# A change to a kernel

A Trainium2 kernel in raw Bass for eight cores. Each change is traced through the code before it is run; then its result is given, and at the end why.

## The inputs

From the reference program:

~~~python
kernel_name = 'mk_sandwich_d1_jaxref_4096_87aedc'
def setup_inputs(seed: int = 0):
    np.random.seed(seed)
    _w = jnp.asarray
    def _L0_attn_setup():
        import jax, jax.numpy as jnp
        import numpy as np
        BLOCK_H = 32
        BLOCK_W = 32
        N_FEAT = 4096
        K_FEAT = 4096
        key = jax.random.key(seed)
        k1, k2, k3 = jax.random.split(key, 3)
        data = jax.random.normal(k1, (4, 1024, K_FEAT), dtype=jnp.float32)
        weight = jax.random.normal(k2, (N_FEAT, K_FEAT), dtype=jnp.float32) * 0.02
        nb, kb = (N_FEAT // BLOCK_H, K_FEAT // BLOCK_W)
        block_pattern = jax.random.randint(k3, (nb, kb), 0, 2, dtype=jnp.int32)
        mask = jnp.repeat(jnp.repeat(block_pattern, BLOCK_H, axis=0), BLOCK_W, axis=1)
        return {'data': data, 'weight': weight, 'mask': mask}
    _L0_attn_in = _L0_attn_setup()
    def _L0_ffn_setup():
        import jax, jax.numpy as jnp
        import numpy as np
        N_EXPERTS = 28
        TOP_K = 2
        RANK = 8
        LORA_ALPHA = 16
        SCALING = LORA_ALPHA / RANK
        TEMP = 1.0
        key = jax.random.key(seed)
        ks = jax.random.split(key, 5)
        B, S, D_IN, D_OUT = (4, 2048, 4096, 4096)
        x = jax.random.normal(ks[0], (B, S, D_IN), dtype=jnp.float32)
        base_W = jax.random.normal(ks[1], (D_OUT, D_IN), dtype=jnp.float32) * (1.0 / np.sqrt(D_IN))
        gate_W = jax.random.normal(ks[2], (N_EXPERTS, D_IN), dtype=jnp.float32) * (1.0 / np.sqrt(D_IN))
        lora_A = jax.random.normal(ks[3], (N_EXPERTS, RANK, D_IN), dtype=jnp.float32) * (1.0 / np.sqrt(D_IN))
        lora_B = jax.random.normal(ks[4], (N_EXPERTS, D_OUT, RANK), dtype=jnp.float32) * 0.01
        return {'x': x, 'base_W': base_W, 'gate_W': gate_W, 'lora_A': lora_A, 'lora_B': lora_B}
    _L0_ffn_in = _L0_ffn_setup()
    _d = {
        "L0_attn_data": _L0_attn_in["data"],
        "L0_attn_weight": _L0_attn_in["weight"],
        "L0_attn_mask": _L0_attn_in["mask"],
        "L0_ffn_base_W": _L0_ffn_in["base_W"],
        "L0_ffn_gate_W": _L0_ffn_in["gate_W"],
        "L0_ffn_lora_A": _L0_ffn_in["lora_A"],
        "L0_ffn_lora_B": _L0_ffn_in["lora_B"],
    }
    _x0 = _d["L0_attn_data"]
    _d["L0_attn_data"] = jax.random.normal(jax.random.fold_in(jax.random.key(seed), 1), (1, 16384, 4096), dtype=_x0.dtype)
    del _x0
    return _d
~~~

## The kernel

This version passes the check below. Parts that the changes do not touch are left out, as marked.

~~~python
import numpy as np
import ml_dtypes
import concourse.bass as bass
import concourse.mybir as mybir
from concourse.bass_utils import run_bass_kernel_spmd
F32 = mybir.dt.float32
BF16 = mybir.dt.bfloat16
I32 = mybir.dt.int32
AF = mybir.ActivationFunctionType
ALU = mybir.AluOpType
AX = mybir.AxisListType
NEG_BIG = -1e30
EPS = 1e-5
RSQRT_SEED = 1597463007.0
D = 4096
T = 2048
NT = 16
KC = 32
SW = 512
NW = 256
NE = 28
R = 8
ER = NE * R
AGW = ER + NE
SCALING = 2.0
SLOT = 16 * SW
G0 = list(range(0, 8))
G1 = list(range(8, 16))
ALL = G0 + G1
BANKS = 8
NARROW = 4
C0W = NW + 2
class Job:
    def __init__(self, n0, nw, col, pieces, tiles, sub=4):
        self.n0 = n0
        self.nw = nw
        self.col = col
        self.pieces = pieces
        self.tiles = tiles
        self.subs = [tiles[i:i + sub] for i in range(0, len(tiles), sub)]
# ... lines 41 to 63 left out
JA, AG_ITEM, JB = jobs()
LAST_ITEM = JB[-2].pieces[1][0]
MISC_SLOT = 3
LAST_SLOT = 4
def places():
    last_misc = JA[8].pieces[0][0]
    slot_of = [MISC_SLOT, 0, 1, 2]
    for item in range(NARROW, LAST_ITEM):
        if item <= last_misc:
            slot_of.append([MISC_SLOT, 0, 1, 2][(item - NARROW) % 4])
        else:
            ages = {w: max(i for i in range(item) if slot_of[i] == w) for w in range(3)}
            slot_of.append(min(ages, key=ages.get))
    slot_of.append(LAST_SLOT)
    assert slot_of[last_misc] == MISC_SLOT
# ... lines 79 to 84 left out
PLACE, LAST_MISC = places()
PACE = {2: (7, 11), 3: (7, 15), 4: (6, 11), 5: (6, 15), 6: (5, 11), 7: (5, 15)}
NCA = 10
NCB = 8
FIRST = """k0 0.0 n0 1.0 n1 2.0 3.0 n2 0.1 4.0 n3 1.1 5.0 n4 2.1 6.0 n5 3.1 7.0 n6 4.1 8.0
# ... lines 90 to 93 left out
BEHIND = ({1: [0], 2: [1], 3: [2], 4: [3], 5: [4], 6: [5], 7: [6, 7]},
          {3: [8], 4: [9], 5: [10], 6: [11, 12], 7: [13], 8: [14], 9: [15]})
def steps():
# ... lines 97 to 110 left out
    for job in JA[9:]:
        for sub in job.subs[-2:]:
            yield "a", job, sub
            for t in BEHIND[0].get(n, []):
                yield "th", None, [t]
            n += 1
# ... lines 117 to 119 left out
    for job in JB[:8]:
        for sub in job.subs[:2]:
            if job is JB[0]:
                yield "tg", None, sub
            yield "b", job, sub
            for t in BEHIND[1].get(n, []):
                yield "th", None, [t]
            n += 1
# ... lines 128 to 141 left out
def narrow(job):
    return job.nw < SW
def direct(job):
    return job in JB[-2:]
# ... lines 146 to 156 left out
        for kind, job, tiles in steps():
            if kind == "cw":
                self.unit_free.append([("cv", 1)])
            elif kind == "mn":
                self.unit_free.append([("cd", tiles[0] + 1)])
            elif kind == "th":
                for _ in range(4):
                    ev += 1
                    self.unit_free.append([("ev", ev)])
                self.rows_done[kind, tiles[0]] = ev
            elif kind == "tg":
                ev += 1
                self.unit_free.append([("ev", ev)])
                for t in tiles:
                    self.rows_done[kind, t] = ev
            elif kind == "h":
                hu += 1
                self.unit_free.append([("hu", hu)])
                if tiles[0] in (G0[-1], G1[-1]):
                    self.item_free[AG_ITEM[job]] = ("hs", hu)
            else:
                for t in tiles:
                    ev += 1
                    m += 1
                    self.unit_free.append([("ev", ev)])
                    if job is JA[0]:
                        self.unit_free[-1].append(("xs", t + 1))
                    self.out_of[kind, job.n0, t] = ev
                    st += 1
                    if not direct(job):
                        self.store_of[kind, t] = st - 1
                    self.sub_done[kind, t] = ev
                    self.mm_of[kind, job.n0, t] = m
                if tiles[-1] == job.tiles[-1]:
                    if len(job.pieces) == 2:
                        first += 1
                        self.item_free[job.pieces[0][0]] = ("ra", first)
                    self.item_free[job.pieces[-1][0]] = ("mm", m)
                    self.jobs_out[kind, job.n0, tiles[-1]] = m
CNT = Count()
def units_of(what, of=None):
    out, n = {}, 0
    for kind, job, tiles in steps():
        if kind == what and (of is None or job is of):
            out[tiles[0]] = n
        n += (4 if kind == "th" else
              1 if kind in ("tg", "cw", "mn") else len(tiles))
    return out
MEAN_UNIT = units_of("mn")
CW_UNIT = units_of("cw")[0]
FIRST_UNIT = units_of("a", JA[0])
SQUARES = {121: [0, 1], 122: [2, 3], 123: [4], 124: [5], 125: [6, 7], 126: [8],
           127: [9], 128: [10, 11, 12, 13], 131: [14, 15], 132: [16, 17], 133:
           [18, 19], 135: [20], 136: [21], 137: [22], 138: [23], 139: [24],
           140: [25], 141: [26, 27], 142: [28], 143: [29], 157: [32], 158:
           [33], 159: [34], 160: [35], 161: [36], 162: [37], 163: [38], 164:
           [39], 165: [40], 166: [41], 167: [42], 168: [43], 169: [44], 170:
           [45], 171: [46], 172: [47], 173: [48], 174: [49], 175: [50], 176:
           [51], 177: [52], 178: [53], 179: [54], 180: [55], 181: [56], 182:
           [57], 183: [58], 184: [59], 185: [60], 186: [61], 187: [62], 188:
           [63]}
SQUARES_TH = {2: [30, 31]}
def host_layouts(W, mask, baseW, gateW, loraA, loraB):
    f = np.float32
    wp = W.reshape(8, SW, 128, 32).transpose(0, 2, 3, 1)
    wt0 = np.ones((128, KC, C0W), dtype=f)
    wt0[:, :, 0:NW] = wp[0][:, :, 0:NW]
    wtn = np.stack([wp[j // 2][:, :, j % 2 * NW:(j % 2 + 1) * NW]
                    for j in range(1, NARROW)])
    wtw = wp[2:].reshape(6, 128, 2, 16, SW).transpose(0, 2, 1, 3, 4)
    mk = mask.reshape(8, 16, 32, 128, 32).transpose(0, 3, 1, 2, 4)
    bw = baseW.reshape(8, SW, 2, 16, 128).transpose(0, 2, 4, 3, 1)
    agf = np.concatenate([loraA.reshape(ER, D).T, gateW.T], axis=1)
    ag = agf.reshape(KC, 128, AGW).transpose(1, 0, 2)
    lbf = np.zeros((256, D), dtype=f)
    lbf[:ER] = loraB.transpose(0, 2, 1).reshape(ER, D)
    lb = lbf.reshape(2, 128, 8, SW).transpose(2, 1, 0, 3)
    idm = np.asarray(np.eye(128).astype(ml_dtypes.bfloat16))
    c = np.ascontiguousarray
    return dict(wt0=wt0.reshape(128, KC * C0W),
                wtn=c(wtn, dtype=f).reshape(NARROW - 1, 128, 32 * NW),
                wtw=c(wtw, dtype=f).reshape(6, 2, 128, 16 * SW),
                mk=c(mk, dtype=np.int32).reshape(8, 128, 16 * 1024),
                bw=c(bw, dtype=f).reshape(8, 2, 128, 16 * SW),
                ag=c(ag, dtype=f).reshape(128, KC * AGW),
                lb=c(lb, dtype=f).reshape(8, 128, 2 * SW),
                id=idm)
def build(nc, io):
    x_ap, xp_ap, y_ap = io["x"], io["xp"], io["y"]
    wt0, wtn, wtw, mk, bw = io["wt0"], io["wtn"], io["wtw"], io["mk"], io["bw"]
    ag, lb, id_ap = io["ag"], io["lb"], io["id"]
    stg = {"a": nc.dram_tensor("stga", [NT, 128, D], BF16).ap(),
           "b": nc.dram_tensor("stgb", [NT, 128, D], BF16).ap()}
    x1s = nc.dram_tensor("x1s", [NT, 128, D], BF16).ap()
    from contextlib import ExitStack
    st_ = ExitStack()
    sb = lambda name, shape, dt: st_.enter_context(nc.sbuf_tensor(name, shape, dt))
    sem = lambda name: st_.enter_context(nc.semaphore(name))
    pair = lambda n: [sem(n + "0"), sem(n + "1")]
    xT = sb("xT", [128, NT * D], BF16)
    ring = sb("ring", [128, 3 * SLOT], BF16)
    misc = sb("misc", [128, 12288], BF16)
    evs = sb("evs", [128, 2 * 1024], BF16)
    reg = sb("reg", [128, 4096], BF16)
    ident = sb("ident", [128, 128], BF16)
    ones = sb("ones", [128, 128], BF16)
    diag = misc[:, 12032:12288]
    junk = sb("junk", [128, 1024], BF16)
    acol = sb("acol", [128, NT * NCA], F32)
    qcol = sb("qcol", [128, NT * NCA], F32)
    bm = sb("bm", [128, 128], F32)
    msum = sb("msum", [128, 128], F32)
    bst = sb("bst", [128, 48], F32)
    sst = sb("sst", [128, 640], F32)
    ps = [st_.enter_context(nc.psum_tensor(f"ps{i}", [128, 512], F32))
          for i in range(BANKS)]
    off = {}
    cur = 0
    for name, n in (("mv", 4), ("v1", 4), ("hv", 4), ("t4", 4), ("xs", NT),
                    ("nm0", NT), ("xv", 4 * NT), ("vy", 4), ("rr", 4), ("asum", 4), ("qsum", 4), ("mu", 4),
                    ("mrA", NT), ("fr", 1), ("rB", NT),
                    ("mrB", NT), ("lg", 4 * NE), ("m8", 32), ("i1", 8),
                    ("i2", 8), ("z1", NE), ("z2", NE), ("k1", 4 * NE),
                    ("k2", 4 * NE)):
        off[name] = cur
        cur += n
    assert cur <= 640
    gx = sb("gx", [128, 36], F32)
    goff = {"d": 0, "e": 4, "o": 8, "p1": 12, "p2": 16, "t": 20, "c1": 24,
            "c2": 28, "t3": 32}
    def S(name, i=0, n=1):
        return sst[:, off[name] + i:off[name] + i + n]
    def G(name, i=0, n=1):
        return gx[:, goff[name] + i:goff[name] + i + n]
    def slot(t):
        return xT[:, t * D:(t + 1) * D]
    def lhsT(t, k):
        return xT[:, t * D + k * 128:t * D + (k + 1) * 128]
    def slot3(t):
        return slot(t).rearrange("p (k z) -> p k z", k=KC, z=128)
    def wslot(item, n=SLOT):
        where = PLACE[item][0]
        if item == 0:
            return misc[:, 0:KC * C0W]
        if where == LAST_SLOT:
            return xT[:, 6 * D:8 * D]
        if where == MISC_SLOT:
            return misc[:, 0:n]
        return ring[:, where * SLOT:where * SLOT + n]
    def quarters():
        used, last, out = [0] * 6, {}, []
        for n in range(4 * NT):
            b = n % 6 if n < 32 else (n - 32) % 5
            out.append((b, used[b], last.get(b)))
            used[b] += 1
            last[b] = n
        return out
    XR = quarters()
    hfb = misc[:, 10240:12288]
    def xr(n):
        b = XR[n][0]
        return misc[:, b * 2048:(b + 1) * 2048].bitcast(F32)
    def mpiece(q):
        if q < 8:
            return xT[:, 8 * D + q * 2048:8 * D + (q + 1) * 2048]
        return reg[:, (q % 2) * 2048:(q % 2 + 1) * 2048]
    wsum = reg[:, 0:1024].bitcast(F32)
    whi = reg[:, 1024:1280]
    wlo = reg[:, 1280:1536]
    cwb = reg[:, 2048:2560].bitcast(F32)
    def hbt(g):
        return reg[:, 0:2048] if g == 0 else misc[:, 0:2048]
    def lbt(j):
        return reg[:, 2048 + (j % 2) * 1024:2048 + (j % 2 + 1) * 1024]
    def fz(t):
        return slot(2 * (t % 3))
    def fx(t):
        return slot(2 * (t % 3) + 1)
    def out_buffers():
        used, out = [0] * 4, []
        for n in range(2 * NT):
            t, q = n // 2, n % 2
            b = q if t < 8 else 2 + t % 2 if q == 0 else t % 2
            out.append((b, used[b]))
            used[b] += 1
        return out
    OUT = out_buffers()
    def fo(n):
        b = OUT[n][0]
        z = misc[:, 2048 + 4096 * b:2048 + 4096 * (b + 1)] if b < 2 else slot(n // 2)
        return z.bitcast(F32)
    s_w = [sem(f"s_w{i}") for i in range(5)]; s_wa = sem("s_wa")
    s_n = [sem(f"s_n{i}") for i in range(NARROW)]
    s_m = pair("s_m"); s_lb = pair("s_lb")
    s_x = [sem(f"s_x{i}") for i in range(NT)]
    s_me = [sem(f"s_me{i}") for i in range(8)]
    s_st = [sem(f"s_st{i}") for i in range(4)]; s_id = sem("s_id")
    s_y = [sem(f"s_y{i}") for i in range(2)]
    s_xr = [sem(f"s_xr{i}") for i in range(6)]
    s_x1w = pair("s_x1w"); c_tg = sem("c_tg")
    s_z = [sem(f"s_z{i}") for i in range(3)]
    s_fx = [sem(f"s_fx{i}") for i in range(3)]
    s_out = [sem(f"s_out{i}") for i in range(4)]
    c_fr = sem("c_fr"); c_fa = sem("c_fa")
    c_tp = sem("c_tp"); c_mm = sem("c_mm"); c_hs = sem("c_hs")
    c_ra = sem("c_ra"); c_ev = sem("c_ev"); c_hu = sem("c_hu")
    c_on = sem("c_on"); c_xs = sem("c_xs"); c_dg = sem("c_dg"); c_mn = sem("c_mn")
    c_cd = sem("c_cd"); c_ws = sem("c_ws"); c_cw = sem("c_cw"); c_cv = sem("c_cv")
    c_nm = sem("c_nm"); c_xv = sem("c_xv"); c_mr = sem("c_mr")
    c_ma = sem("c_ma")
    c_wm = sem("c_wm"); c_v = sem("c_v"); c_x1 = sem("c_x1")
    c_h = sem("c_h"); c_d = sem("c_d")
    c_e = sem("c_e"); c_y = sem("c_y")
    free_sem = {"cv": c_cv, "cd": c_cd, "xs": c_xs, "ev": c_ev, "hu": c_hu, "hs": c_hs, "ra": c_ra, "mm": c_mm}
    def wait_bank(eng, u):
        if u >= BANKS:
            for what, n in CNT.unit_free[u - BANKS]:
                eng.wait_ge(free_sem[what], n)
    def wait_store(eng, d):
        for e in range(max(d - 3, 0), d + 1):
            eng.wait_ge(s_st[e % 4], 16 * (e // 4 + 1))
    def wait_use(eng, pr, n):
        eng.wait_ge(pr[n % 2], 16 * (n // 2 + 1))
    NPIECE = 64
    def wait_mask(eng, q):
        if 4 <= q < 12:
            eng.wait_ge(c_ma, 2 * (q - 3))
        else:
            eng.wait_ge(c_mr, q + 1 if q < 4 else q - 7)
    with nc.Block() as block:
        @block.gpsimd
        def _(g):
            def mask_of(q0, n):
                for q in range(q0, q0 + n):
                    if q in (8, 9):
                        g.wait_ge(c_wm, 1)
                    if q >= 10:
                        wait_mask(g, q - 2)
                    g.dma_start(mpiece(q), mk[q // 8][:, (q % 8) * 2048:
                                                      (q % 8 + 1) * 2048]
                                ).then_inc(s_me[q] if q < 8 else s_m[q % 2], 16)
            def token_rows(t):
                if 8 <= t < 12:
                    wait_mask(g, 2 * (t - 8) + 1)
                for h in range(2):
                    z = slice(2048 * h, 2048 * (h + 1))
                    g.dma_start(slot(t)[:, z], xp_ap[t * 128:(t + 1) * 128, z]
                                ).then_inc(s_x[t], 16)
            def columns(c):
                g.dma_start(wslot(c), wtn[c - 1]).then_inc(s_n[c], 16)
            def weights(item, dst, src):
                where, before, _ = PLACE[item]
                if item == LAST_ITEM:
                    g.wait_ge(c_mm, CNT.mm_of["b", JB[7].n0, G0[-1]])
                elif before is not None:
                    what, n = CNT.item_free[before]
                    g.wait_ge(free_sem[what], n)
                g.dma_start(dst, src).then_inc(s_w[where], 16)
            def a_piece(job, h):
                item = job.pieces[h][0]
                weights(item, wslot(item), wtw[job.n0 // SW - 2][h])
            def low_rank(j):
                if j >= 2:
                    before = JB[j - 2]
                    g.wait_ge(c_mm, CNT.jobs_out["b", before.n0,
                                                 before.tiles[-1]])
                else:
                    wait_mask(g, NPIECE - 1)
                g.dma_start(lbt(j), lb[JB[j].n0 // SW]).then_inc(s_lb[j % 2], 16)
            def b_piece(j, h):
                item = JB[j].pieces[h][0]
                weights(item, wslot(item), bw[JB[j].n0 // SW][h])
            def b_job(j):
                low_rank(j)
                b_piece(j, 0)
                b_piece(j, 1)
            def first_half(h):
                z = slice(16 * h * C0W, 16 * (h + 1) * C0W)
                g.dma_start(wslot(0)[:, z], wt0[:, z]).then_inc(s_n[0] if h else s_wa, 16)
            mask_of(0, 4)
            first_half(0)
            first_half(1)
            token_rows(0)
            token_rows(1)
            mask_of(4, 4)
            columns(1)
            for t in range(2, NT - 2):
                token_rows(t)
            mask_of(8, 2)
            token_rows(NT - 2)
            token_rows(NT - 1)
            mask_of(10, 2)
            columns(2)
            mask_of(12, 4)
            columns(3)
            mask_of(16, 8)
            a_piece(JA[4], 0)
            a_piece(JA[4], 1)
            mask_of(24, 8)
            a_piece(JA[5], 0)
            made = 32
            for j in range(5, len(JA)):
                if made < NPIECE:
                    mask_of(made, 8)
                    made += 8
                a_piece(JA[j], 1)
                if j + 1 < len(JA):
                    a_piece(JA[j + 1], 0)
            weights(AG_ITEM[0], wslot(AG_ITEM[0], KC * AGW), ag)
            for j in range(7):
                b_job(j)
            weights(AG_ITEM[1], wslot(AG_ITEM[1], KC * AGW), ag)
            n = len(JB)
            for j in range(7, n - 2):
                b_job(j)
            b_piece(n - 2, 1)
            low_rank(n - 2)
            b_piece(n - 2, 0)
            b_piece(n - 1, 0)
            low_rank(n - 1)
            b_piece(n - 1, 1)
        @block.sync
        def _(sy):
            sy.dma_start(ident[:], id_ap).then_inc(s_id, 16)
            def load_y(t):
                wait_store(sy, CNT.store_of["a", t])
                sy.dma_start(slot(t), stg["a"][t]).then_inc(s_y[t % 2], 16)
            def load_xr(t, c):
                n = t * 4 + c
                if n == 0:
                    what, m = CNT.item_free[LAST_MISC]
                    sy.wait_ge(free_sem[what], m)
                b, _, last = XR[n]
                if last is not None:
                    sy.wait_ge(c_x1, last + 1)
                sy.dma_start(xr(n), x_ap[t * 128:(t + 1) * 128,
                                         c * 1024:(c + 1) * 1024]
                             ).then_inc(s_xr[b], 16)
            def between(tiles, nbuf):
                end = 4 * (tiles[-1] + 1)
                def load_rows(n0, n1):
                    for n in range(n0, min(n1, end)):
                        load_xr(n // 4, n % 4)
                n = 4 * tiles[0] + nbuf
                load_rows(4 * tiles[0], n)
                load_y(tiles[0])
                load_y(tiles[1])
                for t in tiles:
                    load_rows(n, n + 3)
                    if t + 2 in tiles:
                        load_y(t + 2)
                    sy.wait_ge(c_x1, 4 * (t + 1))
                    sy.dma_start(x1s[t], slot(t)).then_inc(s_x1w[t % 2], 16)
                    load_rows(n + 3, n + 4)
                    n += 4
            between(G0, 6)
            between(G1, 5)
            def load_final(t):
                if t >= 3:
                    sy.wait_ge(c_y, 2 * (t - 2))
                if t in PACE:
                    sy.wait_ge(c_mm, CNT.mm_of["b", PACE[t][0] * SW, PACE[t][1]])
                if t == 0:
                    wait_store(sy, CNT.store_of["b", G0[-1]])
                c = 0 if t < 8 else 2 * SW
                sy.dma_start(fx(t), x1s[t]).then_inc(s_fx[t % 3], 16)
                wait_store(sy, CNT.store_of["b", t])
                sy.dma_start(fz(t)[:, c:], stg["b"][t][:, c:]
                             ).then_inc(s_z[t % 3], 16)
            for t in range(3):
                load_final(t)
            for t in range(NT):
                for q in range(2):
                    n = 2 * t + q
                    sy.wait_ge(c_y, n + 1)
                    sy.dma_start(y_ap[t * 128:(t + 1) * 128,
                                      q * 2048:(q + 1) * 2048],
                                 fo(n)).then_inc(s_out[OUT[n][0]], 16)
                if t + 3 < NT:
                    load_final(t + 3)
            for n in range(2 * NT - 4, 2 * NT):
                b, uses = OUT[n]
                sy.wait_ge(s_out[b], 16 * (uses + 1))
        @block.tensor
        def _(pe):
            u = 0
            hs = 0
            seen = set()
            def bank(n):
                return ps[n % BANKS]
            def piece_ready(kind, item):
                if item in seen:
                    return
                seen.add(item)
                if kind == "a":
                    pe.wait_ge(c_wm, item + 1)
                else:
                    where, _, uses = PLACE[item]
                    pe.wait_ge(s_w[where], 16 * (uses + 1))
            def token_ready(kind, t):
                if (kind, t) in seen:
                    return
                seen.add((kind, t))
                if kind == "a0":
                    pe.wait_ge(s_x[t], 32)
                elif kind == "a":
                    pe.wait_ge(c_cd, t + 1)
                else:
                    pe.wait_ge(c_ev, CNT.rows_done["th", t])
            def turn_gated(n, tiles):
                pe.wait_ge(c_hu, tiles[-1] + 1)
                wait_bank(pe, n)
                for i, t in enumerate(tiles):
                    z8 = (t % 8) * 256
                    for c in range(2):
                        z = (c * 4 + i) * 128
                        ins = pe.transpose(
                            bank(n)[:].bitcast(BF16)[:, z:z + 128],
                            hfb[:, z8 + c * 128:z8 + (c + 1) * 128],
                            ident[:])
                ins.then_inc(c_tg, 1)
# ... lines 578 to 632 left out
                        piece_ready(kind, item)
                        w = wslot(item)
                        if last and gated:
                            turn_gated(*gated)
                            gated = None
                        for i, t in enumerate(tiles):
                            b = bank(u + i)
                            if h == 0:
                                token_ready("a0" if job is JA[0] else kind, t)
                                wait_bank(pe, u + i)
                            for k in range(k0, k1):
                                ins = pe.matmul(
                                    b[:, 0:ow], lhsT(t, k),
                                    w[:, (k - k0) * sw:(k - k0) * sw + ow],
                                    start=(k == 0),
                                    stop=(k == KC - 1 and not low))
                            if last and low:
                                wait_use(pe, s_lb, j)
                                if ("g", t) not in seen:
                                    seen.add(("g", t))
                                    pe.wait_ge(c_ev, CNT.rows_done["tg", t])
                                for c in range(2):
                                    z = c * 1024 + (t % 8) * 128
                                    ins = pe.matmul(
                                        b[:, 0:nw], hbt(t // 8)[:, z:z + 128],
                                        lbt(j)[:, c * SW:(c + 1) * SW],
                                        start=False, stop=(c == 1))
                            if last:
                                ins.then_inc(c_mm, 1)
                            elif tiles[-1] == job.tiles[-1] and t == tiles[-1]:
                                ins.then_inc(c_ra, 1)
                    u += len(tiles)
        @block.scalar
        def _(sc):
            u = 0
            tp = 0
            m = 0
            ev = 0
            def mask_sums(q):
                if q < 8:
                    sc.wait_ge(s_me[q], 16)
                else:
                    sc.wait_ge(s_m[q % 2], 16 * (q // 2 - 3))
                for b in range(2):
                    n = 2 * (q - 4) + b
                    if n:
                        sc.wait_ge(c_ma, n)
                    sc.activation(junk[:], mpiece(q)[:, 1024 * b:1024 * (b + 1)],
                                  AF.Copy, accum_out=msum[:, 2 * q + b:2 * q + b + 1]
                                  ).then_inc(c_ma, 1)
            def squares(n):
                b, uses, _ = XR[n]
                if n == 0:
                    sc.wait_ge(c_ma, 16)
                    sc.wait_ge(c_nm, 1)
                else:
                    sc.wait_ge(c_xv, n)
                sc.wait_ge(s_xr[b], 16 * (uses + 1))
                sc.activation(junk[:], xr(n), AF.Square, bias=S("nm0", n // 4),
                              accum_out=S("xv", n)).then_inc(c_xv, 1)
            def final(t):
                sc.wait_ge(c_fr, t - 7)
                sc.wait_ge(s_z[t % 3], 16 * (t // 3 + 1))
                sc.wait_ge(c_ev, CNT.sub_done["b", t])
                for q in range(2):
                    n = 2 * t + q
                    b, uses = OUT[n]
                    if uses:
                        sc.wait_ge(s_out[b], 16 * uses)
                    sc.activation(fo(n), fz(t)[:, 2048 * q:2048 * (q + 1)],
                                  AF.Identity, bias=S("mrB", t),
                                  scale=S("rB", t)).then_inc(c_fa, 1)
            tg = 0
            d = 0
            mask_sums(4)
            mask_sums(5)
            after = {1: [6, 7], CNT.mm_of["a", 0, 14]: [8], CNT.mm_of["a", 0, 15]: [9],
                     CNT.mm_of["a", NW, 13]: [10], CNT.mm_of["a", NW, 15]: [11]}
            for kind, job, tiles in steps():
                if kind == "tg":
                    tg += 1
                    sc.wait_ge(c_tg, tg)
                    z = (tiles[0] % 8) * 128
                    sc.activation(
                        hbt(tiles[0] // 8).rearrange("p (k z) -> p k z", k=2,
                                                     z=1024)[:, :, z:z + 512],
                        ps[u % BANKS][:].bitcast(BF16).rearrange(
                            "p (k z) -> p k z", k=2, z=512),
                        AF.Copy).then_inc(c_ev, 1)
                    ev += 1
                    u += 1
                elif kind in ("cw", "mn"):
                    u += 1
                elif kind == "th":
                    t = tiles[0]
                    for q in range(4):
                        tp += 1
                        sc.wait_ge(c_tp, tp)
                        sc.activation(slot(t)[:, q * 1024:(q + 1) * 1024],
                                      ps[u % BANKS][:].bitcast(BF16), AF.Copy
                                      ).then_inc(c_ev, 1)
                        ev += 1
                        u += 1
                    for n in SQUARES_TH.get(t, []):
                        squares(n)
                elif kind == "h":
                    t = tiles[0]
                    if t % 4 == 3:
                        sc.wait_ge(c_d, t // 4 + 1)
                        sc.activation(G("e", 0, 4), G("d", 0, 4), AF.Exp
                                      ).then_inc(c_e, 1)
                    u += 1
                else:
                    for t in tiles:
                        col = t * NCA + job.col
                        m += 1
                        sc.wait_ge(c_mm, m)
                        p = ps[u % BANKS][:, 0:job.nw]
                        if direct(job):
                            sc.wait_ge(c_y, 2 * (t - 2))
                            out = fz(t)[:, job.n0:job.n0 + job.nw]
                        else:
                            if d >= 4:
                                sc.wait_ge(s_st[d % 4], 16 * (d // 4))
                            e0 = (d % 4) * SW
                            out = evs[:, e0:e0 + job.nw]
                        sc.activation(out, p, AF.Copy,
                                      accum_out=acol[:, col:col + 1])
                        sc.activation(p, p, AF.Square,
                                      accum_out=qcol[:, col:col + 1]
                                      ).then_inc(c_ev, 1)
                        ev += 1
                        u += 1
                        if direct(job):
                            if job is JB[-2] and t > G1[1]:
                                final(t - 1)
                            if job is JB[-1] and t == G1[1]:
                                final(t - 1)
                            if job is JB[-1] and t == G1[-1]:
                                final(t)
                            continue
                        src = evs[:, e0:e0 + job.nw]
                        dst = stg[kind][t][:, job.n0:job.n0 + job.nw]
                        sc.wait_ge(c_ev, ev)
                        sc.dma_start(dst, src).then_inc(s_st[d % 4], 16)
                        d += 1
                        for q in after.get(m, []):
                            mask_sums(q)
                        for n in SQUARES.get(m, []):
                            squares(n)
        @block.vector
        def _(v):
            nv = {"n": 0}
            def vf(ins):
                ins.then_inc(c_v, 1)
                nv["n"] += 1
            def vw():
                v.wait_ge(c_v, nv["n"])
            def rsqrt(out, n):
                vw()
                vf(v.tensor_scalar(S("hv", 0, n), S("v1", 0, n), -0.5, None,
                                   ALU.mult))
                vf(v.tensor_scalar(out.bitcast(I32), S("v1", 0, n).bitcast(I32),
                                   -0.5, RSQRT_SEED, ALU.mult, ALU.add))
                for _ in range(3):
                    vw()
                    vf(v.tensor_tensor(S("t4", 0, n), out, out, ALU.mult))
                    vw()
                    vf(v.tensor_tensor(S("t4", 0, n), S("t4", 0, n),
                                       S("hv", 0, n), ALU.mult))
                    vw()
                    vf(v.scalar_tensor_tensor(out, S("t4", 0, n), 1.5, out,
                                              ALU.add, ALU.mult))
            def mask_of(q0, n):
                for q in range(q0, q0 + n):
                    if q < 8:
                        v.wait_ge(s_me[q], 16)
                    else:
                        v.wait_ge(s_m[q % 2], 16 * (q // 2 - 3))
                    v.tensor_reduce(msum[:, 2 * q:2 * q + 2],
                                    mpiece(q).rearrange("p (b z) -> p b z",
                                                        b=2, z=1024),
                                    AX.X, ALU.add).then_inc(c_mr, 1)
                mask_set(q0, n)
            def mask_set(q0, n):
                wait_mask(v, q0 + n - 1)
                vf(v.tensor_scalar(bm[:, 2 * q0:2 * (q0 + n)],
                                   msum[:, 2 * q0:2 * (q0 + n)], 0.0, None,
                                   ALU.is_gt))
            def masked(job, h):
                item, k0, k1 = job.pieces[h]
                w3 = wslot(item).rearrange("p (k n) -> p k n", k=k1 - k0,
                                           n=job.nw)
                where, _, uses = PLACE[item]
                vw()
                if narrow(job):
                    v.wait_ge(s_n[item], 16)
                else:
                    v.wait_ge(s_w[where], 16 * (uses + 1))
                for b in range(job.nw // 32):
                    c = job.n0 // 32 + b
# ... lines 834 to 838 left out
            def column_sums(h):
                s3 = wsum.rearrange("p (a n) -> p a n", a=2, n=NW)
                v.wait_ge(s_n[0] if h else s_wa, 16)
                for k in range(16 * h, 16 * h + 16, 2):
                    w2 = first[:, k:k + 2, 0:NW]
                    if k == 0:
                        continue
                    vw()
                    vf(v.tensor_tensor(s3, first[:, 0:2, 0:NW] if k == 2 else s3,
                                       w2, ALU.add))
# ... lines 849 to 865 left out
            def first_columns():
                for b in range(8):
                    w3 = first[:, :, b * 32:(b + 1) * 32]
                    ins = v.scalar_tensor_tensor(
                        w3, w3, bm[:, b:b + 1],
                        cwb[:, b * 32:(b + 1) * 32].unsqueeze(1).to_broadcast(
                            [128, KC, 32]), ALU.mult, ALU.add)
                ins.then_inc(c_wm, 1)
# ... lines 874 to 894 left out
                def cols(a):
                    return a[:, t0 * NCA:(t0 + n) * NCA].rearrange(
                        "p (t c) -> p t c", t=n, c=NCA)[:, :, 0:nc_]
                vf(v.tensor_reduce(S("asum", 0, n), cols(acol), AX.X, ALU.add))
                vf(v.tensor_reduce(S("qsum", 0, n), cols(qcol), AX.X, ALU.add))
                vw()
                vf(v.tensor_scalar(S("mu", 0, n), S("asum", 0, n), 1.0 / D,
                                   None, ALU.mult))
                vw()
                vf(v.tensor_tensor(S("t4", 0, n), S("mu", 0, n),
                                   S("mu", 0, n), ALU.mult))
                vw()
                vf(v.scalar_tensor_tensor(S("v1", 0, n), S("qsum", 0, n),
                                          1.0 / D, S("t4", 0, n), ALU.mult,
                                          ALU.subtract))
                vw()
                if kind == "a":
                    vf(v.tensor_scalar(S("vy", 0, n), S("v1", 0, n), 0.0, None,
                                       ALU.max))
                    vw()
                    return n
                vf(v.tensor_scalar(S("v1", 0, n), S("v1", 0, n), 0.0, EPS,
                                   ALU.max, ALU.add))
                rsqrt(S(rname, t0, n), n)
                vw()
                vf(v.scalar_tensor_tensor(S(mname, t0, n), S("mu", 0, n), -1.0,
                                          S(rname, t0, n), ALU.mult, ALU.mult))
                vw()
                return n
            def between(t):
                first_of = t in (G0[0], G1[0])
                rr = 2 * (t % 2)
                if t % 4 == 0:
                    out_stats("a", list(range(t, t + 4)), NCA, None, None)
                v.wait_ge(c_xv, 4 * (t + 1))
                vf(v.tensor_reduce(S("t4"), S("xv", 4 * t, 4), AX.X, ALU.add))
                if not first_of:
                    vf(v.tensor_scalar(S("v1", 1), S("mv", 2 * ((t - 1) % 2) + 1),
                                       EPS, None, ALU.add))
                vw()
                vf(v.tensor_scalar(S("t4"), S("t4"), EPS / D, EPS * EPS, ALU.mult,
                                   ALU.add))
                vw()
                vf(v.tensor_tensor(S("v1"), S("vy", t % 4), S("t4"), ALU.add))
                rsqrt(S("rr", rr, 1 if first_of else 2), 1 if first_of else 2)
                vw()
                vf(v.scalar_tensor_tensor(S("mrA", t), S("mu", t % 4), -1.0,
                                          S("rr", rr), ALU.mult, ALU.mult))
                vw()
                wait_use(v, s_y, t)
                y = slot(t)
                for c in range(4):
                    n = 4 * t + c
                    vf(v.tensor_scalar(xr(n), xr(n), S("mrA", t), None,
                                       ALU.add))
                    vw()
                    yc = y[:, 1024 * c:1024 * (c + 1)]
                    v.scalar_tensor_tensor(yc, yc, S("rr", rr), xr(n), ALU.mult,
                                           ALU.add).then_inc(c_x1, 1)
                    v.wait_ge(c_x1, n + 1)
                    for e in range(2):
                        vf(v.bn_stats(bst[:, 12 * c + 6 * e:12 * c + 6 * e + 6],
                                      yc[:, 512 * e:512 * (e + 1)]))
                vw()
                vf(v.bn_aggr(S("mv", 2 * (t % 2), 2), bst[:]))
                vw()
                if t in (G0[-1], G1[-1]):
                    vf(v.tensor_scalar(S("v1"), S("mv", 2 * (t % 2) + 1), EPS, None,
                                       ALU.add))
                    rsqrt(S("rr", 2 * ((t + 1) % 2) + 1), 1)
                    vw()
            def rows(t):
                wait_use(v, s_x1w, t)
                v.tensor_scalar(slot(t), slot(t), S("mv", 2 * (t % 2)),
                                S("rr", 2 * ((t + 1) % 2) + 1), ALU.subtract,
                                ALU.mult).then_inc(c_h, 1)
            hu = units_of("h")
            def gates(tiles):
                for i, t in enumerate(tiles):
                    p = ps[hu[t] % BANKS]
                    lg = S("lg", i * NE, NE)
                    v.wait_ge(c_hs, t + 1)
                    vf(v.tensor_copy(lg, p[:, ER:AGW]))
                    vw()
                    vf(v.max(out=S("m8", 8 * i, 8), in_=lg))
                    vw()
                    vf(v.tensor_copy(S("i1"), S("m8", 8 * i)))
                    vf(v.tensor_copy(S("i2", 0, 2), S("m8", 8 * i, 2)))
                    vw()
                    vf(v.match_replace(out=S("z1", 0, NE),
                                       in_to_replace=S("i1", 0, 8),
                                       in_values=lg, imm_value=NEG_BIG))
                    vf(v.match_replace(out=S("z2", 0, NE),
                                       in_to_replace=S("i2", 0, 8),
                                       in_values=lg, imm_value=NEG_BIG))
                    vw()
                    vf(v.tensor_tensor(S("k1", i * NE, NE), S("z1", 0, NE), lg,
                                       ALU.not_equal))
                    vf(v.tensor_tensor(S("k2", i * NE, NE), S("z2", 0, NE), lg,
                                       ALU.not_equal))
                vw()
                m3 = S("m8", 0, 32).rearrange("p (t c) -> p t c", t=4, c=8)
                v.tensor_tensor(G("d", 0, 4).unsqueeze(2), m3[:, :, 1:2],
                                m3[:, :, 0:1], ALU.subtract).then_inc(c_d, 1)
                v.wait_ge(c_e, tiles[0] // 4 + 1)
# ... lines 1000 to 1035 left out
            def final(t):
                if t % 4 == 0:
                    out_stats("b", list(range(t, t + 4)), NCB, "rB", "mrB")
                v.wait_ge(s_fx[t % 3], 16 * (t // 3 + 1))
                for q in range(2):
                    n = 2 * t + q
                    b, uses = OUT[n]
                    if uses:
                        v.wait_ge(s_out[b], 16 * uses)
                    r = slice(2048 * q, 2048 * (q + 1))
                    vf(v.tensor_scalar(fo(n), fx(t)[:, r], S("mrB", t), None,
                                       ALU.add))
                    if q == 0:
                        v.wait_ge(s_z[t % 3], 16 * (t // 3 + 1))
                    vw()
                    v.scalar_tensor_tensor(fo(n), fz(t)[:, r], S("rB", t),
                                           fo(n), ALU.mult, ALU.add
                                           ).then_inc(c_y, 1)
            def last_stats(t):
                out_stats("b", [t], NCB, "rB", "mrB")
                v.tensor_copy(S("fr"), S("rB", t)).then_inc(c_fr, 1)
            def last(t):
                v.wait_ge(s_fx[t % 3], 16 * (t // 3 + 1))
                for q in range(2):
                    n = 2 * t + q
                    v.wait_ge(c_fa, n - 15)
                    v.tensor_tensor(fo(n), fo(n),
                                    fx(t)[:, 2048 * q:2048 * (q + 1)],
                                    ALU.add).then_inc(c_y, 1)
# ... lines 1065 to 1075 left out
            masked(JA[1], 0)
            for t in range(2, NT):
                centred(t)
            mask_set(8, 4)
            masked(JA[2], 0)
            mask_of(12, 4)
            masked(JA[3], 0)
            v.wait_ge(c_xs, NT)
            v.tensor_scalar(S("nm0", 0, NT), S("xs", 0, NT), -1.0 / D, None,
                            ALU.mult).then_inc(c_nm, 1)
            mask_of(16, 8)
            masked(JA[4], 0)
# ... lines 1088 to 1136 left out
def kernel(L0_attn_data, L0_attn_weight, L0_attn_mask, L0_ffn_base_W,
# ... lines 1138 to 1153 left out
    io["x"] = nc.dram_tensor("x", [T, D], F32, kind="ExternalInput").ap()
    io["xp"] = nc.dram_tensor("xp", [T, D], F32, kind="ExternalInput").ap()
    io["y"] = nc.dram_tensor("y", [T, D], F32, kind="ExternalOutput").ap()
    for nm, dt_ in (("wt0", F32), ("wtn", F32), ("wtw", F32), ("mk", I32), ("bw", F32),
                    ("ag", F32), ("lb", F32), ("id", BF16)):
        io[nm] = nc.dram_tensor(nm, list(host[nm].shape), dt_,
# ... lines 1160 to 1171 left out
~~~

## The check

Each version is built for the chip and then run in the instruction-level simulator with its race detector on. The run must end, and the outputs must be finite and agree with the reference within bounds. A version can fail by a data race, a semaphore race, a deadlock, NaN or inf, wrong values, a read of memory that it has not written, or a refusal by the build. The simulator fills memory that was never written with NaN and refuses most reads of bytes that still belong to an earlier tile.

## Change 1, to the kernel above

~~~diff
--- before.py
+++ after.py
@@ -205,17 +205,7 @@
 MEAN_UNIT = units_of("mn")
 CW_UNIT = units_of("cw")[0]
 FIRST_UNIT = units_of("a", JA[0])
-SQUARES = {121: [0, 1], 122: [2, 3], 123: [4], 124: [5], 125: [6, 7], 126: [8],
-           127: [9], 128: [10, 11, 12, 13], 131: [14, 15], 132: [16, 17], 133:
-           [18, 19], 135: [20], 136: [21], 137: [22], 138: [23], 139: [24],
-           140: [25], 141: [26, 27], 142: [28], 143: [29], 157: [32], 158:
-           [33], 159: [34], 160: [35], 161: [36], 162: [37], 163: [38], 164:
-           [39], 165: [40], 166: [41], 167: [42], 168: [43], 169: [44], 170:
-           [45], 171: [46], 172: [47], 173: [48], 174: [49], 175: [50], 176:
-           [51], 177: [52], 178: [53], 179: [54], 180: [55], 181: [56], 182:
-           [57], 183: [58], 184: [59], 185: [60], 186: [61], 187: [62], 188:
-           [63]}
-SQUARES_TH = {2: [30, 31]}
+SQUARES = {58 + n: n for n in range(4 * NT)}
 def host_layouts(W, mask, baseW, gateW, loraA, loraB):
     f = np.float32
     wp = W.reshape(8, SW, 128, 32).transpose(0, 2, 3, 1)
@@ -316,6 +306,8 @@
     def xr(n):
         b = XR[n][0]
         return misc[:, b * 2048:(b + 1) * 2048].bitcast(F32)
+    def vx(n):
+        return misc[:, SLOT + (n % 2) * 2048:SLOT + (n % 2 + 1) * 2048].bitcast(F32)
     def mpiece(q):
         if q < 8:
             return xT[:, 8 * D + q * 2048:8 * D + (q + 1) * 2048]
@@ -353,6 +345,7 @@
     s_st = [sem(f"s_st{i}") for i in range(4)]; s_id = sem("s_id")
     s_y = [sem(f"s_y{i}") for i in range(2)]
     s_xr = [sem(f"s_xr{i}") for i in range(6)]
+    s_vx = pair("s_vx")
     s_x1w = pair("s_x1w"); c_tg = sem("c_tg")
     s_z = [sem(f"s_z{i}") for i in range(3)]
     s_fx = [sem(f"s_fx{i}") for i in range(3)]
@@ -486,6 +479,7 @@
                 if n == 0:
                     what, m = CNT.item_free[LAST_MISC]
                     sy.wait_ge(free_sem[what], m)
+                    sy.wait_ge(c_xv, 4 * NT)
                 b, _, last = XR[n]
                 if last is not None:
                     sy.wait_ge(c_x1, last + 1)
@@ -509,6 +503,14 @@
                     sy.dma_start(x1s[t], slot(t)).then_inc(s_x1w[t % 2], 16)
                     load_rows(n + 3, n + 4)
                     n += 4
+            sy.wait_ge(c_nm, 1)
+            for n in range(4 * NT):
+                t, c = n // 4, n % 4
+                if n >= 2:
+                    sy.wait_ge(c_xv, n - 1)
+                sy.dma_start(vx(n), x_ap[t * 128:(t + 1) * 128,
+                                         c * 1024:(c + 1) * 1024]
+                             ).then_inc(s_vx[n % 2], 16)
             between(G0, 6)
             between(G1, 5)
             def load_final(t):
@@ -681,14 +683,13 @@
                                   AF.Copy, accum_out=msum[:, 2 * q + b:2 * q + b + 1]
                                   ).then_inc(c_ma, 1)
             def squares(n):
-                b, uses, _ = XR[n]
                 if n == 0:
                     sc.wait_ge(c_ma, 16)
                     sc.wait_ge(c_nm, 1)
                 else:
                     sc.wait_ge(c_xv, n)
-                sc.wait_ge(s_xr[b], 16 * (uses + 1))
-                sc.activation(junk[:], xr(n), AF.Square, bias=S("nm0", n // 4),
+                wait_use(sc, s_vx, n)
+                sc.activation(junk[:], vx(n), AF.Square, bias=S("nm0", n // 4),
                               accum_out=S("xv", n)).then_inc(c_xv, 1)
             def final(t):
                 sc.wait_ge(c_fr, t - 7)
@@ -733,8 +734,6 @@
                                       ).then_inc(c_ev, 1)
                         ev += 1
                         u += 1
-                    for n in SQUARES_TH.get(t, []):
-                        squares(n)
                 elif kind == "h":
                     t = tiles[0]
                     if t % 4 == 3:
@@ -778,8 +777,8 @@
                         d += 1
                         for q in after.get(m, []):
                             mask_sums(q)
-                        for n in SQUARES.get(m, []):
-                            squares(n)
+                        if m in SQUARES:
+                            squares(SQUARES[m])
         @block.vector
         def _(v):
             nv = {"n": 0}
~~~

### Trace

1. Hunks in order.
 - `SQUARES = {58 + n: n for n in range(4 * NT)}` replaces the hand-made table and drops `SQUARES_TH`: squares 0..63 now run after evacuations 58..121.
 - `vx(n)`: a new view of `misc`, columns 8192:10240 for even n and 10240:12288 for odd n, as F32 [128, 1024].
 - `s_vx`: a new pair of semaphores.
 - `load_xr`, n == 0: adds `sy.wait_ge(c_xv, 4 * NT)`.
 - A sync loop of 64 loads into `vx` goes before `between(G0, 6)`.
 - `squares(n)`: waits `s_vx` instead of `s_xr[b]` and reads `vx(n)` instead of `xr(n)`.
 - The `SQUARES_TH` loop under "th" goes. The call under evacuations becomes `if m in SQUARES`.

2. Table. n = 0 gives m = 58, n = 31 gives m = 89, n = 63 gives m = 121. The lookup sits after the `continue` for `direct(job)`, and those jobs are `JB[-2:]`. Ten statistics columns (NCA = 10) for each of 16 tiles make 160 "a" evacuations, and the order in `steps` is partly left out. The count `m` rises by one per tile, so each of 58..121 is met once. No remaining line names `SQUARES_TH`.

3. Is `vx(0)` legal over item 0? `wslot(0)` is `misc[:, 0:KC * C0W]`, that is 0:8256, and `vx(0)` starts at 8192, so 64 columns overlap. `vx(1)` covers 10240:12288, which contains `diag` (12032:12288) and equals `hfb`. The first load waits `sy.wait_ge(c_nm, 1)`. The vector queue raises `c_nm` after `centred(t)` for every t and after `v.wait_ge(c_xs, NT)`. The body of `centred` is left out. By its name and the unit table, `xs` for tile 15 follows the first job's matmuls, and the "mn" unit is released by `cd`. The printed order therefore places the last uses of item 0 and `diag` before `c_nm`, as far as it shows.

4. Other occupants of `misc` while `vx` is live. Later weights in `MISC_SLOT` use `misc[:, 0:n]` with n = 8192, ending exactly where `vx` begins, and an item of KC * AGW = 8064 columns would be shorter still. `hfb` is filled by the gating code, which needs x1 rows, and those need `between`. The first `xr` load waits `c_xv` at 64, so buffers 4 (8192:10240) and 5 (10240:12288) are not overwritten before the last square has read `vx`. That pair is closed by the added wait in `load_xr`.

5. The `vx` loop by hand. n = 0 and 1 wait only for `c_nm`. n = 2 waits c_xv >= 1, so square 0 has finished with buffer 0. n = 31 waits 30, so square 29 has finished with buffer 1. n = 63 waits 62, so square 61 is finished. `wait_use(sc, s_vx, n)` asks for 16, 16, 32, ..., and 512 for n = 63. Each semaphore has one load in flight, because load n is issued only after square n - 2, which had itself waited for load n - 2. The DMA page of the Trainium skill asks for one semaphore per in-flight slot, and this meets it. Source and destination are both F32 [128, 1024], so the sync queue makes no cast.

6. Could scalar stall at m = 58? `squares(0)` waits c_ma 16 and c_nm 1. `mask_sums(11)` is tied to job 1's tile 15. `masked(JA[2], 0)` follows `mask_set(8, 4)`, which needs c_ma 16, so job 2 cannot run before job 1's tile 15, and that tile is at m = 32. `c_nm` comes after `masked(JA[3], 0)`. Its masks 12..15 need c_ma 14 and 16 and then the vector's own sums, and `columns(3)` has no wait. Nothing printed between there and `c_nm` asks for an evacuation past 58. Sync had only the ident load ahead of the loop. No cycle appears, although `steps` is partly left out.

7. The waits that left with the moved read. The old `squares(n)` had `sc.wait_ge(s_xr[b], 16 * (uses + 1))`, then read `xr(n)`, then raised `c_xv`. Who now waits for the loads into `xr`, which still signal `.then_inc(s_xr[b], 16)`? The vector's `between(t)` is printed whole. Its printed waits before touching `xr(n)` are `v.wait_ge(c_xv, 4 * (t + 1))`, its own `c_v` and `c_x1` counts, and `wait_use(v, s_y, t)`. It then issues `v.tensor_scalar(xr(n), xr(n), S("mrA", t), None, ALU.add)`. No line there names `s_xr`.

8. Does `c_xv` still stand in for it? Formerly c_xv >= 4 meant squares 0..3 had passed `s_xr`, so the four loads of tile 0 had landed. Now c_xv reaches 64 on `vx` data alone, and the first `load_xr` is issued only after that value. At t = 0 the vector's wait for 4 is therefore met before load 0 has even been issued. At t = 7 the wait for 32, and at t = 15 the wait for 64, are already met as well.

9. Does `s_y` order it? In `between(G0, 6)` sync issues `load_rows(0, 6)` and then `load_y(0)`, so the vector's wait on `s_y[0]` at 16 comes after the issue of loads 0..5. It is not an order of completion. The skill's DMA page says that completion is not FIFO per issuing engine and that only the full increment of a DMA's own semaphore means its data has landed. That page also describes the semaphore write as strongly ordered per SDMA engine, but says a DMA's k engines depend on its shapes, and it grants authors only the completion semaphore as ordering. Nothing here waits for the `xr` load itself.

10. The looser case within the same tile run. After `load_y(0)` and `load_y(1)`, sync issues `load_rows(6, 9)`. For t = 1, chunks n = 6 and 7 are loaded after `load_y(1)` was issued. The vector reaches them after `wait_use(v, s_y, 1)`, its own c_xv wait for 8, and c_x1 counts of its own making. Load 6 waits c_x1 >= 1 (buffer 0, last user 0), which orders it after the old use only. The new read of `xr(6)` has not even an issue-order link to load 6. The DMA write and the vector's read and write of `misc[:, 0:2048]` are therefore unordered. The bytes were written before, so the read finds old rows, not unwritten memory.

11. Remaining places. `rows` and `final` wait on `s_x1w`, `s_fx` and `s_z`, all unchanged. `junk` is still serialised by `c_xv` and `c_ma`. `xv` and `nm0` keep their names and writers.

12. Weighing. The moved read took with it the only wait on `s_xr`, and the vector's use of `xr(n)` depended on it through `c_xv`. The missing order exists on every schedule, and a race detector meets it at the first tiles of `between(G0, 6)`. Wrong values could follow, but come second. The forecast is a data race on `misc` between the `xr` loads and the vector's `tensor_scalar`.

Verdict before the run: it fails with a data race (chance of passing: 4 in 100).

### Result

The version failed with a data race.

~~~text
RaceCondition: Single-core race (core 0)
READ(misc) without proper synchronization with prior op WRITE(misc) that updates s_xr0 to 32, but this READ only waited on s_xr0 >= 16. The prior op is SDMA packets on HWDGE queue of SP (qSPDynamicHW) engines 0,1,2,3,4,5,6,7,8,9,10,11,12,13,14,15 (#73 on engine 0).
Prior Instruction I-486 :  SP DMACopy out=[dt.float32@misc_set:[[6144, 128], [1, 1024]]] in=[dt.float32@x_set+526336:[[4096, 128], [1, 1024]]] queue=qSPDynamicHW mode=Copy oob_is_err=True cce_op=AluOpType.bypass single_packet=False ant_dge_precooked=True  update:S[s_xr0]+=16
Current Instruction I-14957 : DVE TensorScalarPtr out=[dt.float32@misc_set:[[6144, 128], [1, 1024]]] in=[dt.float32@misc_set:[[6144, 128], [1, 1024]], dt.float32@sst_set+133:[[640, 128], [1, 1]]] op0=AluOpType.add reverse0=False op1=AluOpType.bypass reverse1=False apply_transpose=False is_tensor_scalar_addr=False is_scalar_tensor_tensor=False is_tensor_tensor_scan=False negate_second_output=False  update:S[c_v]++1
~~~

## Trying a fix

Step 10 found this: offset 526336 is row 128, column 2048, hence load 6 into buffer 0. I-486 raises s_xr0 to 32; DVE's I-14957, the `tensor_scalar` on `xr(n)`, is ordered only behind 16. The vector queue must wait for each chunk's own `s_xr` count.

~~~diff
--- before.py
+++ after.py
@@ -945,4 +945,6 @@
                 for c in range(4):
                     n = 4 * t + c
+                    b, uses, _ = XR[n]
+                    v.wait_ge(s_xr[b], 16 * (uses + 1))
                     vf(v.tensor_scalar(xr(n), xr(n), S("mrA", t), None,
                                        ALU.add))
~~~

Each chunk now waits for its own load, at 16 times its use number. A buffer's next load waits for `c_x1` of its last user, so one load per semaphore is in flight. Sync issues chunk 6 after `c_x1` 1, before the vector needs it, so no cycle shows. `SQUARES` ends at m = 121, where the old table began, ahead of the rows that need it. The left-out `centred` and `steps` could still hide a conflict with `vx`, but a pass is likelier. Chance of passing: 87 in 100.

The patched version passed the check.

The run confirms the wait and shows no conflict over `vx` in simulation; the patched version was not run on a chip. It cures the fault and keeps the change whole. The cause's "must wait for each chunk's own `s_xr` count" is too wide: full `s_y` already covers loads 0 to 5, so those waits repeat an order. "Ahead of the rows that need it" guessed at the left-out `steps`. No other printed read of `xr(n)` needs mending.

## Why change 1 failed

In the passing kernel `squares(n)` waited on `s_xr[b]` before raising `c_xv`, so the vector's `v.wait_ge(c_xv, 4 * (t + 1))` covered the loads. The rule comes from the DMA page of the Trainium skill: landed data is known by its own full increment, or by the full increment of a later DMA of the same queue on the same SDMA engines. Load 6 has neither ahead of tile 1's read. A chip could read old rows, and the DMA could overwrite the in-place sum (not run).

The trace in hindsight. Steps 7 and 8 decided it, and step 10 names the reported load. Step 9 is false in "It is not an order of completion": `xr` loads and `load_y` both have 128 partitions, so k = 16. The DMA page makes each engine's semaphore write land after every earlier write of that engine. Full `s_y` therefore covers loads 0 to 5, which agrees with the reported 16. The finding needs load 6 onward. Step 6's "that tile is at m = 32" rests on the left-out `steps`, and step 3 on `centred`. The patched version keeps the `vx` loop and the new `SQUARES`, so in simulation those doubts close; the chip is not settled by that.

To carry over. When a read moves to another buffer and its DMA-semaphore wait moves too, list every other read or write of the old buffer that was covered only through that reader's own count, and give it an order of its own.
